# A change to a kernel

A Trainium2 kernel in raw Bass. Each change is traced through the code before it is run; then its result is given, and at the end why.

## The inputs

From the reference program:

~~~python
kernel_name = 'mk_adj_preln_d2_adj_r2_b6f35d'
~~~

The reference program's inputs, by name, type and shape:

~~~text
x: float32 [16, 512, 384]
adj: bool [16, 512, 512]
L0_gnn_W: float32 [12, 384, 32]
L0_gnn_b: float32 [32]
L0_gnn_w_src: float32 [12, 32, 1]
L0_gnn_w_dst: float32 [12, 32, 1]
L0_gnn_H_w: float32 [384, 384]
L0_gnn_H_b: float32 [384]
L1_gnn_Wq: float32 [384, 384]
L1_gnn_bq: float32 [384]
L1_gnn_Wk: float32 [384, 384]
L1_gnn_bk: float32 [384]
L1_gnn_Wv: float32 [384, 384]
L1_gnn_bv: float32 [384]
L1_gnn_Wf: float32 [384, 384]
L1_gnn_bf: float32 [384]
~~~

## The kernel

This version passes the check below. Parts that the changes do not touch are left out, as marked.

~~~python
from contextlib import ExitStack
import concourse.bass as bass
from concourse import mybir
F32, F32R, BF16, U8 = mybir.dt.float32, mybir.dt.float32r, mybir.dt.bfloat16, mybir.dt.uint8
ALU = mybir.AluOpType
ACT = mybir.ActivationFunctionType
AX_X = mybir.AxisListType.X
P = 128
NBATCH, N, D = 16, 512, 384
NT = N // P
KT = D // P
GH, GE = 12, 32
PAIRS = GH // 2
G_RING = 4
AH, AE = 6, 64
APAIRS = AH // 2
EPS = 1e-5
SLOPE = 0.2
NEG = -9.0e15
class Batch:
    def __init__(self, j, c):
        self.j, self.c = j, c
        self.parity = c % 2
    @property
    def index(self):
        return self.j * 2 + self.c
    def half(self):
        return self.j + self.c // 2
class Steps:
    def __init__(self, sem, per_batch):
        self.sem, self.per_batch = sem, per_batch
        self.credit = 2 * per_batch
    def done(self, batch, n):
        return batch.j * (2 * self.per_batch) + ((batch.c + 2) * self.per_batch + n)
class Transfers:
    def __init__(self, sems, count=1):
        self.sems, self.count = sems, count
        self.credit = 16 * count
    def sem(self, batch):
        return self.sems[batch.parity]
    def done(self, batch):
        return batch.half() * (16 * self.count) + 32 * self.count
# ... lines 43 to 47 left out
        att, front, ahead = (Batch(0, c + i) if c + i < NBATCH else None for i in range(3))
        slot(att, front, Batch(0, c - 1) if c > 0 else None, ahead)
    slot(None, None, Batch(0, NBATCH - 1), None)
def dense_slots(slot):
    for c in range(NBATCH + 1):
        att, front, pre = (Batch(0, c + i) if c + i < NBATCH else None for i in range(3))
        slot(att, front, Batch(0, c - 1) if c > 0 else None, pre)
RAW = D + GH + 1
FIRST, SECOND = Batch(0, 0), Batch(0, 1)
# ... lines 57 to 62 left out
LAST = NBATCH - 1
class LayerEnd:
    def __init__(self, nc, ctx):
        def sb(name, shape, dt=F32):
            return ctx.enter_context(nc.sbuf_tensor("a_" + name, shape, dt))
        def sem(name):
            return ctx.enter_context(nc.semaphore("a_" + name))
        def steps(name, per_batch):
            return Steps(sem(name), per_batch)
# ... lines 72 to 77 left out
        self.gate = sb("gate", [P, NT, D])
# ... lines 79 to 93 left out
        self.w_hi = [self.at(f"a_w_hi{i}", [P, KT, D], F32R, i * weight) for i in range(4)]
        self.w_lo = [self.at(f"a_w_lo{i}", [P, KT, D], F32R, (4 + i) * weight) for i in range(4)]
        self.stage = [self.at(f"a_stage{i}", [P, KT, D], F32, (8 + i) * weight) for i in range(2)]
        part = 4 * APAIRS * N
        self.adj8 = self.at("a_adj8", [P, NT, N], U8, 12 * weight)
# ... lines 99 to 109 left out
        self.twice_in = [Steps(sem(f"twice_in{g}"), 32) for g in range(APAIRS)]
        self.mask = [behind(f"a_mask{i}", [P, NT, N], BF16, 3 * part + 2 * i * NT * N) for i in range(2)]
# ... lines 112 to 117 left out
        self.alone_sp, self.alone_dve, self.alone_pool = sem("alone_sp"), sem("alone_dve"), sem("alone_pool")
        self.alone_act = sem("alone_act")
        self.raw_in = Steps(sem("raw_in"), 16)
        self.gate_in = Steps(sem("gate_in"), 16)
        self.h0_in = Steps(sem("h0_in"), 16)
        self.x_in = Steps(sem("x_in"), 16)
# ... lines 124 to 136 stand in the diff
        self.qk_hi = steps("qk_hi", 4 * APAIRS)
        self.qk_lo = steps("qk_lo", 4 * APAIRS)
        self.front_bank = [ctx.enter_context(nc.psum_tensor(f"a_ps_f{i}", [P, 512], F32)) for i in range(2)]
        self.stat_done = steps("stat_done", NT)
        self.mv_done = steps("mv_done", NT)
# ... lines 142 to 146 left out
    def at(self, name, shape, dt, offset):
        assert self.base + offset <= self.end
        return self.nc.alloc_sbuf_tensor_at(name, shape, dt, offset=self.base + offset)
def load_parts(sp, le, parts, b):
# ... lines 151 to 153 left out
    sp.dma_start(le.hmean[:, :], parts["hmean"][b.index, :, :].broadcast_to([P, D])).then_inc(le.hmean_in.sem, 16)
    sp.dma_start(le.gate[:, :, :], parts["gate"][b.index, :, :, :]).then_inc(le.gate_in.sem, 16)
# ... lines 156 to 166 left out
def load_adj(sp, le, adj, f):
    sp.wait_ge(le.mask_done.sem, le.mask_done.done(f, 0))
    sp.sem_inc(le.alone_sp, 1)
    sp.dma_start(le.adj8[:, :, :], adj[f.index, :, :].rearrange("(t p) m -> p t m", p=P)
                 ).then_inc(le.adj_in.sem, 16)
def gather(pool, le, b, t):
# ... lines 173 to 176 left out
    pool.tensor_tensor(num, num, le.rden[:, t].unsqueeze(2).broadcast_to([P, GH, GE]), ALU.mult
                       ).then_inc(le.feat_done.sem, 1)
    pool.wait_ge(le.feat_done.sem, le.feat_done.done(b, 3 * t + 1))
    pool.tensor_tensor(feat, feat, le.bias1[:, :], ALU.add).then_inc(le.feat_done.sem, 1)
    pool.wait_ge(le.feat_done.sem, le.feat_done.done(b, 3 * t + 2))
    pool.wait_ge(le.share_done.sem, le.share_done.done(b, t + 1))
    pool.tensor_tensor(feat, feat, le.guest[:, t], ALU.add).then_inc(le.feat_done.sem, 1)
# ... lines 184 to 194 stand in the diff
    pool.tensor_tensor(le.feat[:, t], le.feat[:, t], le.h0[:, t], ALU.add).then_inc(le.x1_done.sem, 1)
def add_guest(pool, le, b):
    pool.wait_ge(le.x_in.sem, le.x_in.done(b, 16))
    pool.wait_ge(le.hT_ready.sem, le.hT_ready.done(b, 0))
    pool.wait_ge(le.x1_done.sem, le.x1_done.done(b, 2 * NT))
    for t in range(NT):
        pool.tensor_tensor(le.h1[:, t], le.feat[:, t], le.guest[:, t], ALU.add).then_inc(le.x1_done.sem, 1)
# ... lines 202 to 213 left out
def exponential(act, le, b, t):
    act.wait_ge(le.feat_done.sem, le.feat_done.done(b, 3 * t + 3))
    act.activation(le.guest[:, t], le.feat[:, t], ACT.Exp, bias=-1.0).then_inc(le.ex_done.sem, 1)
def norm_relu(act, le, f, tiles=range(NT)):
# ... lines 218 to 222 left out
def weight_hi(act, le, i):
    act.wait_ge(le.weights_in[i], 16)
    act.activation(le.w_hi[i][:, :, :], le.stage[i][:, :, :], ACT.Identity).then_inc(le.const_hi, 1)
def weight_lo(dve, le, i):
    dve.wait_ge(le.const_hi, i + 1)
    dve.tensor_tensor(le.w_lo[i][:, :, :], le.stage[i][:, :, :], le.w_hi[i][:, :, :], ALU.subtract
                      ).then_inc(le.const_lo, 1)
def elu(dve, le, b, t):
    dve.wait_ge(le.ex_done.sem, le.ex_done.done(b, t + 1))
    dve.scalar_tensor_tensor(out=le.feat[:, t], in0=le.guest[:, t], scalar=1.0, in1=le.feat[:, t],
                             op0=ALU.min, op1=ALU.max).then_inc(le.elu_done.sem, 1)
    dve.wait_ge(le.elu_done.sem, le.elu_done.done(b, 2 * t + 1))
    dve.wait_ge(le.h0_in.sem, le.h0_in.done(b, 16))
    dve.scalar_tensor_tensor(out=le.feat[:, t], in0=le.feat[:, t], scalar=-1.0, in1=le.h0[:, t],
                             op0=ALU.add, op1=ALU.subtract).then_inc(le.elu_done.sem, 1)
def norm_stats(dve, le, f, tiles=range(NT)):
# ... lines 239 to 250 left out
    dve.tensor_scalar(le.mv[:, :, 1], le.mv[:, :, 1], EPS, None, ALU.add).then_inc(le.var_eps.sem, 1)
def norm_shift(dve, le, f):
    dve.wait_ge(le.rstd_done.sem, le.rstd_done.done(f, 1))
    dve.wait_ge(le.h1_done.sem, le.h1_done.done(f, 0))
    dve.scalar_tensor_tensor(out=le.shift[:, :], in0=le.mv[:, :, 0], scalar=-1.0, in1=le.rstd[:, :],
                             op0=ALU.mult, op1=ALU.mult).then_inc(le.shift_done.sem, 1)
def first_transpose(pe, le, k):
    if k >= 2:
        pe.wait_ge(le.hi_done.sem, le.hi_done.done(FIRST, k - 1))
        pe.wait_ge(le.lo_done.sem, le.lo_done.done(FIRST, k - 1))
    for t in range(NT):
        pe.wait_ge(le.h1_done.sem, le.h1_done.done(FIRST, t + 1))
        mm = pe.transpose(le.front_bank[k % 2][:, t * P:(t + 1) * P], le.h1[:, t, k * P:(k + 1) * P], le.ident[:, :])
    mm.then_inc(le.hT_ready.sem, 1)
def first_transposed_hi(act, le, k):
    act.wait_ge(le.hT_ready.sem, le.hT_ready.done(FIRST, k + 1))
    act.activation(le.hT_hi[:, k], le.front_bank[k % 2][:, :], ACT.Identity).then_inc(le.hi_done.sem, 1)
def first_transposed_lo(dve, le, k):
    dve.wait_ge(le.hi_done.sem, le.hi_done.done(FIRST, k + 1))
    dve.tensor_tensor(le.hT_lo[:, k], le.front_bank[k % 2][:, :], le.hT_hi[:, k], ALU.subtract
                      ).then_inc(le.lo_done.sem, 1)
# ... lines 272 to 274 left out
def split_hi(act, le, f, n, bank):
    g, i = n // 2, n % 2
    out = (le.q_both, le.k_twice)[i][score_slot(f, g)]
    for a in range(2):
        own = HALF[a]
        act.activation(out[a][own, :], bank[own, :], ACT.Identity, bias=le.b_cols[own, i, g:g + 1]
                       ).then_inc(le.qk_hi.sem, 1)
def split_lo(dve, le, f, n, bank):
# ... lines 283 to 285 left out
    for a in range(2):
        own, to = HALF[a], HALF[1 - a if i == 0 else a]
        dve.wait_ge(le.qk_hi.sem, le.qk_hi.done(f, 2 * n + a + 1))
        dve.scalar_tensor_tensor(out=lo[a][to, :], in0=bank[own, :], scalar=le.b_cols[own, i, g:g + 1],
                                 in1=hi[a][own, :], op0=ALU.add, op1=ALU.subtract).then_inc(le.qk_lo.sem, 1)
def double_keys(act, le, f, g):
    act.wait_ge(le.qk_hi.sem, le.qk_hi.done(f, 4 * g + 4))
# ... lines 293 to 296 left out
def clear_rest(pool, le):
    for slot in le.k_rest:
        for a in range(2):
            pool.memset(slot[a][HALF[1 - a], :].bitcast(F32), 0.0).then_inc(le.rest_clear, 1)
    pool.wait_ge(le.rest_clear, 4)
def first_qk(pe, le, n):
    if n == 0:
        pe.wait_ge(le.hi_done.sem, le.hi_done.done(FIRST, KT))
        pe.wait_ge(le.lo_done.sem, le.lo_done.done(FIRST, KT))
        pe.wait_ge(le.const_lo, 2)
    g, i = n // 2, n % 2
    cols = slice(g * P, (g + 1) * P)
# ... lines 309 to 329 left out
def graph_phase(nc, block, le, stored, x, adj, w, w_src, w_dst, h_w, h_b, parts, g_rows, x1,
                w_q, w_k, w_v, w_f, b_qkv, b_g):
    with ExitStack() as ctx:
        def sb(name, shape, dt=F32):
            return ctx.enter_context(nc.sbuf_tensor("g_" + name, shape, dt))
        def sem(name):
            return ctx.enter_context(nc.semaphore("g_" + name))
        def steps(name, per_batch):
            return Steps(sem(name), per_batch)
# ... lines 339 to 341 left out
        w_hi, w_lo = sb("w_hi", [P, KT, D], F32R), sb("w_lo", [P, KT, D], F32R)
# ... lines 343 to 354 left out
        adj8 = [le.at(f"g_adj8_{i}", [P, NT, N], U8, rest + (5 + i) * row) for i in range(2)]
# ... lines 356 to 368 left out
        gate = sb("gate", [P, NT, D])
# ... lines 370 to 383 left out
        ps_f = [ctx.enter_context(nc.psum_tensor(f"g_ps_f{i}", [P, 512], F32)) for i in range(3)]
# ... lines 385 to 388 left out
        alone_sp, alone_dve, alone_pool = sem("alone_sp"), sem("alone_dve"), sem("alone_pool")
# ... lines 390 to 402 left out
        hi_done = steps("hi_done", KT)
        lo_done = steps("lo_done", KT)
# ... lines 405 to 413 left out
        gate_done = steps("gate_done", NT)
# ... lines 415 to 432 left out
        front_uses = (
# ... lines 434 to 443 left out
        place = {use[0]: n for n, use in enumerate(front_uses)}
        def bank(name, i=0):
            return ps_f[place[(name, i)] % 3]
        def wait_bank(pe, batch, name, i=0):
            n = place[(name, i)] - 3
            for done, count in front_uses[n % len(front_uses)][1:]:
                pe.wait_ge(done.sem, done.done(batch, count if n >= 0 else count - done.per_batch))
# ... lines 451 to 456 left out
        def _(sp):
# ... lines 458 to 469 left out
            for r in range(4):
                for src, at in ((w_src, 0), (w_dst, 32), (w_dst, 64)):
                    cols = flat[GE * r:GE * (r + 1), r + at:r + at + 2 * (P + 4) + 1:P + 4]
# ... lines 473 to 493 left out
            def store_gate(batch):
                sp.wait_ge(gate_done.sem, gate_done.done(batch, NT))
                sp.sem_inc(alone_sp, 1)
                sp.dma_start(parts["gate"][batch.index, :, :, :], gate[:, :, :]).then_inc(gate_out.sem, 16)
# ... lines 498 to 505 left out
            def store_g(batch):
                sp.wait_ge(grow_done.sem, grow_done.done(batch, 1))
                sp.sem_inc(alone_sp, 1)
                sp.dma_start(g_rows[batch.parity, :, :], g_row[0:GH, :]).then_inc(g_out.sem, 16)
                sp.wait_ge(g_out.sem, g_out.done(batch, 16))
                sp.sem_inc(alone_sp, 1)
            def spread_g(batch, pr):
# ... lines 513 to 515 left out
                sp.dma_start(g_all[:, at:at + 2],
                             g_rows[batch.parity, 2 * pr:2 * pr + 2, :].rearrange("(o h) n -> o h n", o=1)
                             .broadcast_to([P, 2, N])).then_inc(g_in[pr].sem, 16)
# ... lines 519 to 528 left out
            def load_weights_qk():
                sp.wait_ge(h2_done.sem, h2_done.done(Batch(0, NBATCH - 1), 2))
                sp.sem_inc(alone_sp, 1)
                sp.wait_ge(h0_out.sem(Batch(0, NBATCH - 1)), h0_out.done(Batch(0, NBATCH - 1)))
# ... lines 533 to 535 left out
            def load_weights_vf():
                sp.wait_ge(hm_done.sem, hm_done.done(Batch(0, NBATCH - 1), 1))
# ... lines 538 to 540 left out
            def slot(att, front, tail, ahead):
# ... lines 542 to 568 left out
                if at in (2, 9):
                    pre = FIRST if at == 2 else SECOND
# ... lines 571 to 580 left out
        def _(pool):
# ... lines 582 to 597 left out
            def slot(att, f, tail, ahead):
# ... lines 599 to 601 left out
                if at == 2:
                    pool.wait_ge(le.consts_in, 16 * 2)
                    pool.tensor_scalar(le.bias1[:, :], le.bias1[:, :], 1.0, None, ALU.add).then_inc(le.bias_made, 1)
# ... lines 605 to 622 left out
        def _(act):
# ... lines 624 to 633 left out
            def weights():
                act.wait_ge(w_in, 16)
                act.activation(w_hi[:, :, :], stage[:, 0], ACT.Identity).then_inc(const_hi, 1)
# ... lines 637 to 656 left out
            def front_transposed(f):
                act.wait_ge(z_ready.sem, z_ready.done(f, 0))
                act.wait_ge(lo_done.sem, lo_done.done(f, 0))
                act.wait_ge(cslo_done.sem, cslo_done.done(f, 0))
                act.wait_ge(cshi_done.sem, cshi_done.done(f, 0))
                for k in range(KT):
                    act.wait_ge(hT_ready.sem, hT_ready.done(f, k + 1))
                    act.activation(hT_hi[:, k], bank("hT", k)[:, :], ACT.Identity,
                                   accum_out=colsum[:, k:k + 1]).then_inc(hi_done.sem, 1)
            def front_colsum(f):
                act.wait_ge(hi_done.sem, hi_done.done(f, KT))
# ... lines 668 to 670 left out
            def front_h(f, *tiles):
                act.wait_ge(thT_ready.sem, thT_ready.done(f, 0))
                act.wait_ge(h2_done.sem, h2_done.done(f, 0))
                for t in tiles:
                    act.wait_ge(h_ready.sem, h_ready.done(f, t + 1))
                    act.activation(th[:, t], bank("h", t)[:, 0:D], ACT.Tanh).then_inc(th_done.sem, 1)
                    act.activation(hs[:, t], bank("h", t)[:, 0:D], ACT.Copy).then_inc(hs_done.sem, 1)
            def front_thT(f):
                act.wait_ge(rows_ready.sem, rows_ready.done(f, 0))
                for k in range(KT):
                    act.wait_ge(thT_ready.sem, thT_ready.done(f, k + 1))
                    act.activation(thT[:, k], bank("thT", k)[:, :], ACT.Copy).then_inc(thT_done.sem, 1)
            def gates(f):
                act.wait_ge(gate_out.sem, gate_out.done(f, 0))
                for t in range(NT):
                    act.wait_ge(z_ready.sem, z_ready.done(f, t + 1))
                    act.activation(gate[:, t], gate_bank(f, t)[:, 0:D], ACT.Tanh, scale=0.5
                                   ).then_inc(gate_done.sem, 1)
            def mean(f):
                act.wait_ge(hmean_out.sem, hmean_out.done(f, 0))
                act.wait_ge(hm_ready.sem, hm_ready.done(f, 1))
                act.activation(hmean[:, :], bank("hm")[:, 0:D], ACT.Copy).then_inc(hm_done.sem, 1)
# ... lines 693 to 711 left out
            def front_qb(f):
# ... lines 713 to 716 left out
                act.activation(qb[f.parity][:, :, :], turned[:, :, 32:76], ACT.Copy).then_inc(qb_done.sem, 1)
# ... lines 718 to 749 left out
            def slot(att, f, tail, ahead):
# ... lines 751 to 778 left out
        def _(pe):
# ... lines 780 to 783 left out
            def split_product(out, pairs, bias=None):
                terms = []
                for a_hi, a_lo, b_hi, b_lo in pairs:
                    terms += [(a_hi, b_hi), (a_hi, b_lo), (a_lo, b_hi)]
                if bias is not None:
                    terms.append(bias)
                for n, (lhs, rhs) in enumerate(terms):
                    mm = pe.matmul(out, lhs, rhs, start=n == 0, stop=n == len(terms) - 1)
                return mm
            def front_transpose(f):
                for k in range(KT):
                    wait_bank(pe, f, "hT", k)
# ... lines 796 to 811 left out
            def front_linear(f, name, tiles, r_hi, r_lo, ready):
                pe.wait_ge(hi_done.sem, hi_done.done(f, KT))
                pe.wait_ge(lo_done.sem, lo_done.done(f, KT))
                if f.index == 0:
                    pe.wait_ge(const_lo, 5 if name == "h" else 8)
                for t in tiles:
# ... lines 818 to 820 left out
                    cols = slice(t * P, (t + 1) * P)
# ... lines 822 to 874 left out
            def slot(att, f, tail, ahead):
# ... lines 876 to 881 left out
                for pr in range(PAIRS):
                    if att is not None:
                        if pr == 0:
                            pe.wait_ge(h2_done.sem, h2_done.done(att, 2))
                        if (att.index, pr) == (0, 1):
                            pe.wait_ge(gate_done.sem, gate_done.done(att, 2))
# ... lines 888 to 907 left out
        def _(dve):
# ... lines 909 to 917 left out
            def weights():
                dve.wait_ge(const_hi, 1)
                dve.tensor_tensor(w_lo[:, :, :], stage[:, 0], w_hi[:, :, :], ALU.subtract).then_inc(const_lo, 1)
# ... lines 921 to 930 left out
            def front_norm(f):
# ... lines 932 to 942 left out
                dve.tensor_scalar(mv[:, :, 1], mv[:, :, 1], EPS, None, ALU.add).then_inc(var_eps.sem, 1)
            def front_shift(f):
                dve.wait_ge(rstd_done.sem, rstd_done.done(f, 1))
                dve.wait_ge(h0_done.sem, h0_done.done(f, 0))
                dve.scalar_tensor_tensor(out=shift[:, :], in0=mv[:, :, 0], scalar=-1.0, in1=rstd[:, :],
                                         op0=ALU.mult, op1=ALU.mult).then_inc(shift_done.sem, 1)
            def front_transposed(f):
                dve.wait_ge(z_ready.sem, z_ready.done(f, 0))
                for k in range(KT):
                    dve.wait_ge(hi_done.sem, hi_done.done(f, k + 1))
                    dve.tensor_tensor(hT_lo[:, k], bank("hT", k)[:, :], hT_hi[:, k], ALU.subtract
                                      ).then_inc(lo_done.sem, 1)
# ... lines 955 to 985 left out
            def front_h2(f):
# ... lines 987 to 990 left out
                dve.tensor_tensor(h2[p][:, :, :, 0:GE],
                                  hs[:, :, :].rearrange("p t (h e) -> p t h e", h=GH),
                                  qb[p][:, :, 32:32 + GH].unsqueeze(3).broadcast_to([P, NT, GH, GE]),
                                  ALU.mult).then_inc(h2_done.sem, 1)
                dve.tensor_copy(h2[p][:, :, :, GE], qb[p][:, :, 32:32 + GH]).then_inc(h2_done.sem, 1)
            def probabilities(b, pr, part):
# ... lines 997 to 1002 left out
                for m in range(2 * part, 2 * part + 2):
                    for a in range(2):
# ... lines 1005 to 1007 left out
                        dve.scalar_tensor_tensor(out=prob[:, n % 8], in0=g_all[:, g_slot(b, pr) + a],
                                                 scalar=qb[p][:, m, h:h + 1], in1=adjT[p][:, m],
                                                 op0=ALU.max, op1=ALU.mult).then_inc(prob_done.sem, 1)
            def finish(b):
# ... lines 1012 to 1018 left out
                dve.tensor_copy(tile[:, :, D + GH], lone[b.parity][:, :]).then_inc(final_done.sem, 1)
# ... lines 1020 to 1023 left out
            def lead(at, pr):
                if at in ELU_PARTS_AT and pr in (3, 5):
                    for b, t in ELU_PARTS_AT[at][pr // 4:pr // 4 + 1]:
                        elu(dve, le, b, t)
                if (at, pr) == (LAST - 1, 1):
                    norm_stats(dve, le, FIRST)
                if (at, pr) == (LAST - 1, 2):
                    norm_shift(dve, le, FIRST)
                if (at, pr) == (LAST, 1):
# ... lines 1033 to 1036 left out
                if at == LAST and pr in (2, 3):
                    first_qk_lo(dve, le, pr - 2)
                if (at, pr) == (LAST, 5):
                    weight_lo(dve, le, 2)
                    weight_lo(dve, le, 3)
            def slot(att, f, tail, ahead):
# ... lines 1043 to 1059 left out
            graph_slots(slot)
def dense_phase(nc, block, le, stored, x, parts, x1, rdn_rows, adj, b_f, out):
    with ExitStack() as ctx:
        def sb(name, shape, dt=F32):
            return ctx.enter_context(nc.sbuf_tensor("a_" + name, shape, dt))
        def sem(name):
            return ctx.enter_context(nc.semaphore("a_" + name))
        def steps(name, per_batch):
            return Steps(sem(name), per_batch)
        ident, w_hi, w_lo, b_cols = le.ident, le.w_hi, le.w_lo, le.b_cols
        h1, hT_hi, hT_lo, mask = le.h1, le.hT_hi, le.hT_lo, le.mask
        assert nc.sbuf_base == le.end
# ... lines 1072 to 1081 left out
        bf_all = sb("bf_all", [P, D])
        res = sb("res", [P, NT, D])
        c_hi = [sb(f"c_hi{i}", [P, APAIRS, N], F32R) for i in range(2)]
        c_lo = [sb(f"c_lo{i}", [P, APAIRS, N], F32R) for i in range(2)]
        def psum(name, dims=(512,)):
            return ctx.enter_context(nc.psum_tensor("a_" + name, [P, *dims], F32))
        ps_s = [psum(f"ps_s{i}") for i in range(2)]
        ps_p = [psum(f"ps_p{i}") for i in range(2)]
        ps_o = psum("ps_o")
        ps_m = psum("ps_m")
        ps_f = le.front_bank
        bf_in, rdn_clear = sem("bf_in"), sem("rdn_clear")
        alone_sp, alone_dve, alone_pool = le.alone_sp, le.alone_dve, le.alone_pool
# ... lines 1095 to 1101 stand in the diff
        v_ready = steps("v_ready", NT)
        v_done = steps("v_done", NT)
        score_ready = steps("score_ready", AH * NT)
        max_done = steps("max_done", AH * NT)
        exp_done = steps("exp_done", AH * NT)
        probT_ready = steps("probT_ready", AH * NT)
        probT_act = steps("probT_act", APAIRS * NT)
        probT_dve = steps("probT_dve", APAIRS * NT)
        av_done = steps("av_done", APAIRS * 2 * NT)
        rdn_done = steps("rdn_done", APAIRS)
        turned_done = steps("turned_done", APAIRS)
        alone_act = le.alone_act
        rdn_out = Steps(sem("rdn_out"), 64 * APAIRS)
        rdn_in = [Steps(sem(f"rdn_in{g}"), 32) for g in range(APAIRS)]
        ctx_done = steps("ctx_done", APAIRS)
        chi_done = steps("chi_done", APAIRS)
# ... lines 1118 to 1158 stand in the diff
                return None
            g = (e - lag) // NT - 1
            batch, g = (att, g) if g >= 0 else (tail, g + APAIRS)
            return None if batch is None else (batch, g)
        def entry_at(att, tail, e, lag):
            n = e - lag
            batch, n = (att, n) if n >= 0 else (tail, n + E)
            return None if batch is None else (batch, n)
        def prob_slot(b, g, t, a):
            return 8 * ((b.parity + g) % 2) + 2 * t + a
# ... lines 1169 to 1171 left out
        def _(sp):
            for s in (res_in, out_stored, rdn_out, *rdn_in):
                sp.sem_inc(s.sem, s.credit)
            sp.dma_start(bf_all[:, :], b_f.rearrange("(o n) -> o n", o=1).broadcast_to([P, D])).then_inc(bf_in, 16)
            store_x1(sp, le, x1, SECOND)
            def load_residual(b):
                if b.index < LAST:
# ... lines 1179 to 1182 left out
                sp.dma_start(sums(b)[:, :, :], x1[b.index, :, :].rearrange("(t p) d -> p t d", p=P)
                             ).then_inc(last_in if b.index == LAST else res_in.sem, 16)
            def store(b):
                sp.wait_ge(res_done.sem, res_done.done(b, NT))
                sp.sem_inc(alone_sp, 1)
                sp.dma_start(out[b.index, :, :].rearrange("(t p) d -> p t d", p=P), res[:, :, :]
                             ).then_inc(out_stored.sem, 16)
            def store_last(b):
                for t in range(NT):
                    sp.wait_ge(res_done.sem, res_done.done(b, t + 1))
                    sp.sem_inc(alone_sp, 1)
                    sp.dma_start(out[b.index, t * P:(t + 1) * P, :], sums(b)[:, t]).then_inc(last_stored, 16)
# ... lines 1195 to 1200 stand in the diff
                    load_residual(tail)
                if att is not None and att.index == LAST:
                    load_residual(att)
# ... lines 1204 to 1211 stand in the diff
            sp.wait_ge(last_stored, 16 * NT)
        @block.gpsimd
        def _(pool):
            pool.sem_inc(res_biased.sem, res_biased.credit)
            def make_mask(f):
# ... lines 1217 to 1232 stand in the diff
                    gather(pool, le, pre, 1)
                if f is not None:
                    norm_rstd(pool, le, f)
                if pre is not None:
                    gather(pool, le, pre, 2)
                    gather(pool, le, pre, 3)
                    half_gate(pool, le, pre)
                if tail is not None and tail.index < LAST:
# ... lines 1241 to 1251 stand in the diff
            pool.wait_ge(stored.raw_out.sem(END), stored.raw_out.done(END))
            pool.wait_ge(bf_in, 16)
            dense_slots(slot)
        @block.scalar
        def _(act):
            for s in (v_done, exp_done, probT_act, chi_done):
                act.sem_inc(s.sem, s.credit)
            def front_transposed(f, k):
                act.wait_ge(qk_ready.sem, qk_ready.done(f, 0))
                act.wait_ge(lo_done.sem, lo_done.done(f, 0))
                act.wait_ge(hT_ready.sem, hT_ready.done(f, k + 1))
                act.activation(hT_hi[:, k], bank("hT", k)[:, :], ACT.Identity).then_inc(hi_done.sem, 1)
            def front_qk(f, n):
                act.wait_ge(score_ready.sem, score_ready.done(f, 8 * (n // 2 - 1)))
                act.wait_ge(qk_lo.sem, qk_lo.done(f, 2 * n + 2 - 8))
                act.wait_ge(qk_ready.sem, qk_ready.done(f, n + 1))
                split_hi(act, le, f, n, bank("qk", n))
            def values(f, t):
                act.wait_ge(av_done.sem, av_done.done(f, -2 * E))
                act.wait_ge(v_ready.sem, v_ready.done(f, t + 1))
                act.activation(v[f.parity][:, t], bank("v", t)[:, 0:D], ACT.Copy).then_inc(v_done.sem, 1)
# ... lines 1273 to 1278 left out
            def spread_rdn(b, g):
# ... lines 1280 to 1283 left out
                for a in range(2):
                    act.dma_start(rdn_all[g % 2][HALF[a], :],
                                  rdn_rows[g, NT * a:NT * (a + 1), :].rearrange("(o t) n -> o (t n)", o=1)
                                  .broadcast_to([AE, N])).then_inc(rdn_in[g].sem, 16)
            def context_hi(b, g):
                act.wait_ge(ctx_done.sem, ctx_done.done(b, g + 1))
                act.wait_ge(f_ready.sem, f_ready.done(b, -NT))
                act.activation(c_hi[b.parity][:, g], context[:, :], ACT.Identity, bias=b_cols[:, 2, g:g + 1]
                               ).then_inc(chi_done.sem, 1)
            def exponentials(b, e, a):
# ... lines 1294 to 1297 left out
                act.wait_ge(rdn_done.sem, rdn_done.done(b, g - APAIRS + 1))
# ... lines 1299 to 1304 left out
            def fronts(att, f, e):
                if att is not None:
                    for n in OWN_QK_AT.get(e, ()):
                        front_qk(att, n)
                    for t in V_AT.get(e, ()):
                        values(att, t)
                if f is not None:
                    for k in TRANSPOSE_AT.get(e, ()):
                        front_transposed(f, k)
                    for n in NEXT_QK_AT.get(e, ()):
                        front_qk(f, n)
            def slot(att, f, tail, pre):
                for e in range(E):
# ... lines 1318 to 1321 left out
                    turned = entry_at(att, tail, e, NT)
# ... lines 1323 to 1330 left out
                        context_hi(*pair)
                    for step, lag in ((store_rdn, 1), (spread_rdn, 2)):
                        pair = pair_at(att, tail, e, lag)
                        if pair is not None:
                            step(*pair)
# ... lines 1336 to 1343 stand in the diff
            dense_slots(slot)
        @block.tensor
        def _(pe):
            for s in (v_ready, score_ready, probT_ready, av_done, f_ready):
                pe.sem_inc(s.sem, s.credit)
            def split_product(out, pairs):
                terms = []
                for a_hi, a_lo, b_hi, b_lo in pairs:
                    terms += [(a_hi, b_hi), (a_hi, b_lo), (a_lo, b_hi)]
                for n, (lhs, rhs) in enumerate(terms):
# ... lines 1354 to 1360 stand in the diff
                                      h1[:, t, k * P:(k + 1) * P], ident[:, :])
                mm.then_inc(hT_ready.sem, 1)
            def front_qk(f, n):
# ... lines 1364 to 1370 stand in the diff
                              [(w_hi[i][:, k, cols], w_lo[i][:, k, cols], hT_hi[:, k], hT_lo[:, k])
                               for k in range(KT)]).then_inc(qk_ready.sem, 1)
            def values(f, t):
                if f.index == 0 and t == 0:
                    pe.wait_ge(le.const_lo, 4)
                wait_bank(pe, f, "v", t)
                cols = slice(t * P, (t + 1) * P)
                split_product(bank("v", t)[:, 0:D],
                              [(hT_hi[:, k, cols], hT_lo[:, k, cols], w_hi[2][:, k], w_lo[2][:, k])
                               for k in range(KT)]).then_inc(v_ready.sem, 1)
            def scores(b, e):
                g, t = e // NT, e % NT
                if t == 0:
                    pe.wait_ge(qk_hi.sem, qk_hi.done(b, 4 * g + 4))
                    pe.wait_ge(qk_lo.sem, qk_lo.done(b, 4 * g + 4))
                    pe.wait_ge(le.twice_in[g].sem, le.twice_in[g].done(b, 32))
                cols = slice(t * P, (t + 1) * P)
                at = score_slot(b, g)
                for a in range(2):
                    pe.wait_ge(max_done.sem, max_done.done(b, 2 * e + a - 1))
                    q = le.q_both[at][a][:, cols]
# ... lines 1392 to 1394 left out
            def turn_prob(b, n):
# ... lines 1396 to 1398 left out
                for a, evacuated in enumerate((probT_act, probT_dve)):
# ... lines 1400 to 1404 left out
            def attend(b, n):
                g, m = n // NT, n % NT
                if m == 0:
                    pe.wait_ge(ctx_done.sem, ctx_done.done(b, g))
                    pe.wait_ge(v_done.sem, v_done.done(b, NT))
                for a, evacuated in enumerate((probT_act, probT_dve)):
                    h = 2 * g + a
                    pe.wait_ge(evacuated.sem, evacuated.done(b, n + 1))
                    pe.matmul(ps_o[64 * a:64 * a + AE, :], v[b.parity][:, m, AE * h:AE * (h + 1)],
                              probT[:, 2 * (n % 2) + a], start=m == 0, stop=m == NT - 1
                              ).then_inc(av_done.sem, 1)
            def project_pairs(b, t, pairs):
                pe.wait_ge(chi_done.sem, chi_done.done(b, pairs[-1] + 1))
                pe.wait_ge(clo_done.sem, clo_done.done(b, pairs[-1] + 1))
                cols = slice(t * P, (t + 1) * P)
                c = b.parity
                for k in pairs:
                    for m, (lhs, rhs) in enumerate(((c_hi[c][:, k, cols], w_hi[3][:, k]),
                                                    (c_hi[c][:, k, cols], w_lo[3][:, k]),
                                                    (c_lo[c][:, k, cols], w_hi[3][:, k]))):
                        mm = pe.matmul(out_bank(b, t)[:, 0:D], lhs, rhs, start=k == 0 and m == 0,
                                       stop=k == APAIRS - 1 and m == 2)
                if pairs[-1] == APAIRS - 1:
# ... lines 1428 to 1433 stand in the diff
                    project_pairs(b, t, range(APAIRS - 1, APAIRS))
# ... lines 1435 to 1464 stand in the diff
                        for n in NEXT_QK_AT.get(e, ()):
                            front_qk(f, n)
            pe.wait_ge(stored.raw_done.sem, stored.raw_done.done(END, 2 * PAIRS))
            pe.wait_ge(le.rest_clear, 4)
            dense_slots(slot)
        @block.vector
        def _(dve):
            for s in (max_done, probT_dve, rdn_done, turned_done, ctx_done, clo_done, res_done):
                dve.sem_inc(s.sem, s.credit)
            def front_transposed(f, k):
                dve.wait_ge(qk_ready.sem, qk_ready.done(f, 0))
                dve.wait_ge(hi_done.sem, hi_done.done(f, k + 1))
                dve.tensor_tensor(hT_lo[:, k], bank("hT", k)[:, :], hT_hi[:, k], ALU.subtract
                                  ).then_inc(lo_done.sem, 1)
            def front_qk(f, n):
                dve.wait_ge(score_ready.sem, score_ready.done(f, 8 * (n // 2 - 1)))
                split_lo(dve, le, f, n, bank("qk", n))
            def row_max(b, e, a):
                g, t = e // NT, e % NT
# ... lines 1484 to 1490 stand in the diff
                                         in1=mask[b.parity][:, t],
                                         scale=-1.0 / AE ** 0.5, scalar=3.0e38, op0=ALU.add, op1=ALU.min,
                                         accum_out=neg_max[:, h, t:t + 1]).then_inc(max_done.sem, 1)
            def evacuate(b, n):
# ... lines 1495 to 1505 left out
            def scale_context(b, g):
# ... lines 1507 to 1510 left out
                dve.tensor_tensor(context[:, :], ps_o[:, :], rdn_all[g % 2][:, :], ALU.mult).then_inc(ctx_done.sem, 1)
            def context_lo(b, g):
                dve.wait_ge(chi_done.sem, chi_done.done(b, g + 1))
                dve.wait_ge(ctx_done.sem, ctx_done.done(b, g + 1))
                dve.wait_ge(f_ready.sem, f_ready.done(b, -NT))
                dve.scalar_tensor_tensor(out=c_lo[b.parity][:, g], in0=context[:, :], scalar=b_cols[:, 2, g:g + 1],
                                         in1=c_hi[b.parity][:, g], op0=ALU.add, op1=ALU.subtract
# ... lines 1518 to 1524 stand in the diff
                    for n in OWN_QK_AT.get(e, ()):
                        front_qk(att, n)
                if f is not None:
                    for k in TRANSPOSE_AT.get(e, ()):
                        front_transposed(f, k)
                    for n in NEXT_QK_AT.get(e, ()):
                        front_qk(f, n)
            def slot(att, f, tail, pre):
                for e in range(E):
# ... lines 1534 to 1536 left out
                    if tail is not None and e in RESIDUAL_AT:
                        residual(tail, RESIDUAL_AT[e])
                    fronts(att, f, e - 1)
                    turned = entry_at(att, tail, e, NT)
                    if turned is not None:
                        evacuate(*turned)
                    for step, lag in ((invert, 0), (scale_context, 4), (context_lo, 5)):
                        pair = pair_at(att, tail, e, lag)
                        if pair is not None:
                            step(*pair)
                    if f is not None:
                        if e in STATS_AT:
# ... lines 1549 to 1556 stand in the diff
            dve.memset(rdn[:, :], 0.0).then_inc(rdn_clear, 1)
            dve.wait_ge(rdn_clear, 1)
            dense_slots(slot)
def build(nc, x, adj, g_w, g_b, g_w_src, g_w_dst, g_h_w, g_h_b,
          w_q, w_k, w_v, w_f, b_qkv, b_f, out):
    def scratch(name, shape):
        return nc.dram_tensor(name, shape, F32, kind="Internal").ap()
    parts = {
        "h0": scratch("h0_scratch", [NBATCH, P, NT, D]),
        "gate": scratch("gate_scratch", [NBATCH, P, NT, D]),
# ... lines 1567 to 1570 left out
    rdn_rows = scratch("rdn_rows_scratch", [APAIRS, 2 * NT, P])
    g_rows = scratch("g_rows_scratch", [2, GH, N])
    with ExitStack() as ctx:
        def sem(name):
            return ctx.enter_context(nc.semaphore("g_" + name))
        def steps(name, per_batch):
            return Steps(sem(name), per_batch)
        le, stored = LayerEnd(nc, ctx), Parts(sem, steps)
# ... lines 1579 to 1605 left out
~~~

## The check

Each version is built for the chip and then run in the instruction-level simulator with its race detector on. The run must end, and the outputs must be finite and agree with the reference within bounds. A version can fail by a data race, a semaphore race, a deadlock, NaN or inf, wrong values, a read of memory that it has not written, or a refusal by the build. The simulator fills memory that was never written with NaN and refuses most reads of bytes that still belong to an earlier tile. The race detector takes semaphore waits and drains, with what follows from them, as order. Queue order serves between TensorE's matmuls and transposes, except in the row-tile case below; on another engine it does not order a compute instruction's write after an earlier compute instruction's read, whatever the distance. It also counts as data races, when nothing orders them, two engines on one PSUM bank and 32-partition quadrant, reads included; two matmuls from different row tiles of one tiling mode into one bank and quadrant; and two Pool instructions in which different Q7 cores both read or both write the same 16 partitions, the cores being counted from each operand's start partition. A wait on an engine's compute instruction covers its earlier compute instructions. Most reads of SBUF or PSUM bytes last written under another tensor's name are refused, padding included.

## Change 1, to the kernel above

~~~diff
--- before.py
+++ after.py
@@ -124,13 +124,13 @@
         self.hmean_in = Steps(sem("hmean_in"), 16)
         self.x1_out = Steps(sem("x1_out"), 16)
         self.adj_in = Steps(sem("adj_in"), 16)
-        self.gate_done = steps("gate_done", 1)
+        self.gate_done = steps("gate_done", NT)
         self.share_done = steps("share_done", NT)
         self.feat_done = steps("feat_done", 3 * NT)
         self.ex_done = steps("ex_done", NT)
         self.elu_done = steps("elu_done", 2 * NT)
         self.x1_done = steps("x1_done", 3 * NT)
-        self.mask_done = steps("mask_done", 1)
+        self.mask_done = steps("mask_done", NT)
         self.hi_done = steps("hi_done", KT)
         self.lo_done = steps("lo_done", KT)
         self.qk_ready = steps("qk_ready", 2 * APAIRS)
@@ -184,11 +184,10 @@
 def half_gate(pool, le, b):
     pool.wait_ge(le.gate_in.sem, le.gate_in.done(b, 16))
     pool.sem_inc(le.alone_pool, 1)
-    pool.tensor_scalar(le.gate[:, :, :], le.gate[:, :, :], 0.5, 0.5, ALU.mult, ALU.add
-                       ).then_inc(le.gate_done.sem, 1)
+    for t in range(NT):
+        pool.tensor_scalar(le.gate[:, t], le.gate[:, t], 0.5, 0.5, ALU.mult, ALU.add).then_inc(le.gate_done.sem, 1)
 def blend(pool, le, b, t):
-    if t == 0:
-        pool.wait_ge(le.gate_done.sem, le.gate_done.done(b, 1))
+    pool.wait_ge(le.gate_done.sem, le.gate_done.done(b, t + 1))
     pool.wait_ge(le.elu_done.sem, le.elu_done.done(b, 2 * t + 2))
     pool.tensor_tensor(le.feat[:, t], le.feat[:, t], le.gate[:, t], ALU.mult).then_inc(le.x1_done.sem, 1)
     pool.wait_ge(le.x1_done.sem, le.x1_done.done(b, 2 * t + 1))
@@ -1095,7 +1094,7 @@
         hT_ready, h1_done = le.hT_ready, le.h1_done
         mask_done = le.mask_done
         res_in = Steps(sem("res_in"), 16)
-        res_biased = steps("res_biased", 1)
+        res_biased = steps("res_biased", NT)
         out_stored = Steps(sem("out_stored"), 16)
         last_in, last_stored = sem("last_in"), sem("last_stored")
         hi_done, lo_done, qk_ready, qk_hi, qk_lo = le.hi_done, le.lo_done, le.qk_ready, le.qk_hi, le.qk_lo
@@ -1118,41 +1117,55 @@
         clo_done = steps("clo_done", APAIRS)
         f_ready = steps("f_ready", NT)
         res_done = steps("res_done", NT)
-        front_uses = (
-            [(("hT", k), (hi_done, k + 1), (lo_done, k + 1)) for k in range(KT)]
-            + [(("qk", n), (qk_hi, 2 * n + 2), (qk_lo, 2 * n + 2)) for n in range(2 * (APAIRS - 1))]
-            + [(("v", t), (v_done, t + 1)) for t in range(NT)]
-            + [(("qk", n), (qk_hi, 2 * n + 2), (qk_lo, 2 * n + 2)) for n in range(2 * (APAIRS - 1), 2 * APAIRS)]
-        )
-        place = {use[0]: n for n, use in enumerate(front_uses)}
+        def qk_use(n):
+            return ("qk", n), (qk_hi, 2 * n + 2), (qk_lo, 2 * n + 2)
+        def v_use(t):
+            return ("v", t), (v_done, t + 1)
+        def hT_use(k):
+            return ("hT", k), (hi_done, k + 1), (lo_done, k + 1)
+        def out_use(t):
+            return ("out", t), (res_done, t + 1)
+        OWN, NEXT, PREVIOUS = 0, 1, -1
+        ring_uses = [
+            (OWN, qk_use(2)), (OWN, qk_use(3)), (OWN, v_use(0)), (OWN, v_use(1)), (OWN, v_use(2)),
+            (OWN, qk_use(4)), (OWN, qk_use(5)), (OWN, v_use(3)),
+            (NEXT, hT_use(0)), (NEXT, hT_use(1)), (PREVIOUS, out_use(0)), (NEXT, hT_use(2)), (PREVIOUS, out_use(1)),
+            (NEXT, qk_use(0)), (NEXT, qk_use(1)), (PREVIOUS, out_use(2)), (PREVIOUS, out_use(3)), (NEXT, qk_use(1)),
+        ]
+        ring = [*le.front_bank, ps_m]
+        assert len(ring_uses) % len(ring) == 0
+        place = {}
+        for n, (_, use) in enumerate(ring_uses):
+            place.setdefault(use[0], n)
         def bank(name, i):
-            return ps_f[place[(name, i)] % 2]
-        def wait_bank(pe, batch, name, i):
-            n = place[(name, i)]
-            last = n - 2 if n >= 2 else max(m for m in range(len(front_uses)) if m % 2 == n)
-            for done, count in front_uses[last][1:]:
-                pe.wait_ge(done.sem, done.done(batch, count if n >= 2 else count - done.per_batch))
+            return ring[place[(name, i)] % len(ring)]
+        def wait_bank(pe, att, name, i):
+            n = place[(name, i)] - len(ring)
+            slot = att if n >= 0 else Batch(att.j, att.c - 1)
+            whose, use = ring_uses[n]
+            for done, count in use[1:]:
+                pe.wait_ge(done.sem, done.done(Batch(slot.j, slot.c + whose), count))
         E = APAIRS * NT
         def sums(b):
             return le.h0 if b.index == LAST else res
         last_banks = [ps_s[0], ps_s[1], ps_f[0], ps_f[1]]
         def out_bank(b, t):
-            return last_banks[t] if b.index == LAST else ps_m
-        V_AT = {2: (0, 1), 3: (2, 3)}
-        OWN_QK_AT = {0: (2,), 1: (3,), 4: (4,), 5: (5,)}
-        NEXT_QK_AT = {8: (0,), 9: (1,)}
+            return last_banks[t] if b.index == LAST else bank("out", t)
+        V_AT = {2: (0,), 3: (1, 2), 5: (3,)}
+        OWN_QK_AT = {1: (2, 3), 4: (4,), 5: (5,)}
+        NEXT_QK_AT = {9: (0, 1)}
         TRANSPOSE_AT = {6: (0, 1), 7: (2,)}
-        PROJECT_AT = {6: 0, 7: 1, 10: 2, 11: 3}
-        RESIDUAL_AT = {7: 0, 8: 1, 11: 2}
-        LAST_RESIDUAL_AT = {11: 3}
+        PROJECT_AT = {7: 0, 8: 1, 10: 2, 11: 3}
+        RESIDUAL_AT = {8: 0, 9: 1}
+        LAST_RESIDUAL_AT = {10: 2, 11: 3}
         OWN_DOUBLE_AT = {2: 1, 6: 2}
         NEXT_DOUBLE_AT = {10: 0}
-        STATS_AT = {0: (0, 1), 2: (2, 3)}
-        SHIFT_AT = 3
-        NORM_AT = {4: (0, 1), 5: (2, 3)}
-        SHARE_AT = {1: (0, 1), 2: (2, 3)}
-        EXP_AT = (2, 3, 5, 6)
-        ELU_AT = (3, 4, 6, 7)
+        STATS_AT = {0: (0, 1), 1: (2, 3)}
+        SHIFT_AT = 2
+        NORM_AT = {3: (0, 1), 4: (2, 3)}
+        SHARE_AT = {1: (0, 1, 2, 3)}
+        EXP_AT = {3: (0, 1), 5: (2,), 8: (3,)}
+        ELU_AT = {4: (0, 1), 6: (2,), 9: (3,)}
         END = Batch(0, NBATCH - 1)
         def pair_at(att, tail, e, lag):
             if (e - lag) % NT:
@@ -1195,6 +1208,8 @@
             def slot(att, f, tail, pre):
                 if pre is not None:
                     load_parts(sp, le, parts, pre)
+                if tail is not None and tail.index > 0:
+                    store(Batch(tail.j, tail.c - 1))
                 if f is not None:
                     load_adj(sp, le, adj, f)
                 if tail is not None and tail.index < LAST:
@@ -1204,8 +1219,6 @@
                 if pre is not None:
                     load_x(sp, le, x, pre)
                     store_x1(sp, le, x1, pre)
-                if tail is not None and tail.index < LAST:
-                    store(tail)
             dense_slots(slot)
             store_last(END)
             sp.wait_ge(out_stored.sem, out_stored.done(Batch(0, NBATCH - 2), 16))
@@ -1217,16 +1230,17 @@
                 pool.wait_ge(le.adj_in.sem, le.adj_in.done(f, 16))
                 pool.wait_ge(max_done.sem, max_done.done(f, -AH * NT))
                 pool.sem_inc(alone_pool, 1)
-                pool.tensor_scalar(mask[f.parity][:, :, :], le.adj8[:, :, :], -NEG, NEG, ALU.mult, ALU.add
-                                   ).then_inc(mask_done.sem, 1)
+                for t in range(NT):
+                    pool.tensor_scalar(mask[f.parity][:, t], le.adj8[:, t], -NEG, NEG, ALU.mult, ALU.add
+                                       ).then_inc(mask_done.sem, 1)
             def add_bias(b):
                 if b.index == LAST:
                     pool.wait_ge(last_in, 16)
                 else:
                     pool.wait_ge(res_in.sem, res_in.done(b, 16))
-                pool.tensor_tensor(sums(b)[:, :, :], sums(b)[:, :, :],
-                                   bf_all[:, :].unsqueeze(1).broadcast_to([P, NT, D]), ALU.add
-                                   ).then_inc(res_biased.sem, 1)
+                pool.sem_inc(alone_pool, 1)
+                for t in range(NT):
+                    pool.tensor_tensor(sums(b)[:, t], sums(b)[:, t], bf_all[:, :], ALU.add).then_inc(res_biased.sem, 1)
             def slot(att, f, tail, pre):
                 if pre is not None:
                     gather(pool, le, pre, 0)
@@ -1241,11 +1255,14 @@
                     add_bias(tail)
                 if att is not None and att.index == LAST:
                     add_bias(att)
+                if pre is not None:
+                    blend(pool, le, pre, 0)
+                    blend(pool, le, pre, 1)
                 if f is not None:
                     make_mask(f)
                 if pre is not None:
-                    for t in range(NT):
-                        blend(pool, le, pre, t)
+                    blend(pool, le, pre, 2)
+                    blend(pool, le, pre, 3)
                     add_guest(pool, le, pre)
             make_mask(FIRST)
             add_guest(pool, le, SECOND)
@@ -1336,8 +1353,8 @@
                     if pre is not None:
                         for t in SHARE_AT.get(e, ()):
                             lone_share(act, le, pre, t)
-                        if e in EXP_AT:
-                            exponential(act, le, pre, EXP_AT.index(e))
+                        for t in EXP_AT.get(e, ()):
+                            exponential(act, le, pre, t)
                     if f is not None and e in NORM_AT:
                         norm_relu(act, le, f, NORM_AT[e])
             act.wait_ge(stored.raw_out.sem(END), stored.raw_out.done(END))
@@ -1354,7 +1371,7 @@
                     mm = pe.matmul(out, lhs, rhs, start=n == 0, stop=n == len(terms) - 1)
                 return mm
             def front_transpose(f, k):
-                wait_bank(pe, f, "hT", k)
+                wait_bank(pe, Batch(f.j, f.c - 1), "hT", k)
                 for t in range(NT):
                     pe.wait_ge(h1_done.sem, h1_done.done(f, t + 1))
                     mm = pe.transpose(bank("hT", k)[:, t * P:(t + 1) * P],
@@ -1364,7 +1381,7 @@
                 if n == 0:
                     pe.wait_ge(hi_done.sem, hi_done.done(f, KT))
                     pe.wait_ge(lo_done.sem, lo_done.done(f, KT))
-                wait_bank(pe, f, "qk", n)
+                wait_bank(pe, f if n >= 2 else Batch(f.j, f.c - 1), "qk", n)
                 g, i = n // 2, n % 2
                 cols = slice(g * P, (g + 1) * P)
                 split_product(bank("qk", n)[:, :],
@@ -1428,6 +1445,7 @@
                     mm.then_inc(f_ready.sem, 1)
             def project_last(b):
                 pe.wait_ge(max_done.sem, max_done.done(b, AH * NT))
+                pe.wait_ge(res_done.sem, res_done.done(Batch(b.j, b.c - 1), NT))
                 for t in range(NT):
                     project_pairs(b, t, range(APAIRS - 1))
                 for t in range(NT):
@@ -1435,30 +1453,32 @@
             def project(b, t):
                 pe.wait_ge(chi_done.sem, chi_done.done(b, APAIRS))
                 pe.wait_ge(clo_done.sem, clo_done.done(b, APAIRS))
-                pe.wait_ge(res_done.sem, res_done.done(b, t))
+                wait_bank(pe, Batch(b.j, b.c + 1), "out", t)
                 cols = slice(t * P, (t + 1) * P)
                 c = b.parity
-                split_product(ps_m[:, 0:D], [(c_hi[c][:, k, cols], c_lo[c][:, k, cols], w_hi[3][:, k], w_lo[3][:, k])
+                split_product(out_bank(b, t)[:, 0:D], [(c_hi[c][:, k, cols], c_lo[c][:, k, cols], w_hi[3][:, k], w_lo[3][:, k])
                                              for k in range(KT)]).then_inc(f_ready.sem, 1)
             def slot(att, f, tail, pre):
                 for e in range(E):
                     if att is not None:
                         scores(att, e)
+                    if e % 2 == 0:
+                        for lag in (NT + 2, NT + 1):
+                            entry = entry_at(att, tail, e, lag)
+                            if entry is not None:
+                                attend(*entry)
                     entry = entry_at(att, tail, e, NT)
                     if entry is not None:
                         turn_prob(*entry)
-                    entry = entry_at(att, tail, e, NT + 1)
-                    if entry is not None:
-                        attend(*entry)
                     if tail is not None and att is not None and e in PROJECT_AT:
                         project(tail, PROJECT_AT[e])
                     if att is None and e == NT:
                         project_last(tail)
                     if att is not None:
+                        for n in OWN_QK_AT.get(e, ()):
+                            front_qk(att, n)
                         for t in V_AT.get(e, ()):
                             values(att, t)
-                        for n in OWN_QK_AT.get(e, ()):
-                            front_qk(att, n)
                     if f is not None:
                         for k in TRANSPOSE_AT.get(e, ()):
                             front_transpose(f, k)
@@ -1484,7 +1504,7 @@
                 h = 2 * g + a
                 dve.wait_ge(score_ready.sem, score_ready.done(b, 2 * e + a + 1))
                 if e == 0:
-                    dve.wait_ge(mask_done.sem, mask_done.done(b, 1))
+                    dve.wait_ge(mask_done.sem, mask_done.done(b, NT))
                 dve.wait_ge(probT_ready.sem, probT_ready.done(b, 8 * (g - 1)))
                 dve.sem_inc(alone_dve, 1)
                 dve.tensor_tensor_reduce(out=prob[:, prob_slot(b, g, t, a)], in0=ps_s[a][:, :],
@@ -1518,7 +1538,7 @@
                                          ).then_inc(clo_done.sem, 1)
             def residual(b, t):
                 dve.wait_ge(f_ready.sem, f_ready.done(b, t + 1))
-                dve.wait_ge(res_biased.sem, res_biased.done(b, 1))
+                dve.wait_ge(res_biased.sem, res_biased.done(b, t + 1))
                 dve.tensor_tensor(sums(b)[:, t], out_bank(b, t)[:, 0:D], sums(b)[:, t], ALU.add).then_inc(res_done.sem, 1)
             def fronts(att, f, e):
                 if att is not None:
@@ -1549,8 +1569,9 @@
                             norm_stats(dve, le, f, STATS_AT[e])
                         if e == SHIFT_AT:
                             norm_shift(dve, le, f)
-                    if pre is not None and e in ELU_AT:
-                        elu(dve, le, pre, ELU_AT.index(e))
+                    if pre is not None:
+                        for t in ELU_AT.get(e, ()):
+                            elu(dve, le, pre, t)
                     if tail is not None and e in LAST_RESIDUAL_AT:
                         residual(tail, LAST_RESIDUAL_AT[e])
             dve.wait_ge(stored.raw_out.sem(END), stored.raw_out.done(END))
~~~

### Trace

1. The diff, hunk by hunk.
 - `le.gate_done` and `le.mask_done` go from 1 to NT=4 steps per batch.
 - `half_gate` and `blend` work per tile on `le.gate`.
 - `res_biased` becomes NT steps.
 - `front_uses` over two banks becomes `ring_uses` (18 entries) over three, `front_bank[0]`, `front_bank[1]`, `ps_m`. `out_bank` and `wait_bank` are new, and the schedule tables move.
 - SP `store` moves to the next slot.
 - `make_mask` and `add_bias` are per tile, and the `blend` calls surround `make_mask`.
 - ACT and DVE use dicts for `EXP_AT` and `ELU_AT`.
 - PE: batch arguments of `wait_bank`, an added wait in `project_last`, the ring wait in `project`, attends paired on even e, OWN_QK before V.
 - DVE: `row_max` waits for NT masks; `residual` waits for t+1.

2. Gate, mask and bias counts. `blend` waits `gate_done.done(b, t + 1)` and Pool increments once per tile, so t=3 is met by the fourth. `row_max` waits `mask_done.done(b, NT)`, the last of four. `load_adj` waits `mask_done.done(f, 0)`, all of the previous batch's tiles. `residual` t waits tile t of the bias. Every new Pool instruction starts at partition 0 on SBUF operands, so each Q7 core keeps its own 16 partitions, and PSUM is not touched. These close.

3. Ring places, bank = place % 3: qk2 0, qk3 1, v0 2, v1 3 (bank 0), v2 4 (1), qk4 5 (2), qk5 6 (0), v3 7 (1), hT0 8 (2), hT1 9 (0), out0 10 (1), hT2 11 (2), out1 12 (0), qk0 13 (1), qk1 14 (2), out2 15 (0), out3 16 (1). Entry 17 repeats qk1, and `setdefault` keeps 14. PE order by e: qk2, qk3 at 1; v0 at 2; v1, v2 at 3; qk4 at 4; qk5, v3 at 5; hT0, hT1 at 6; out0 then hT2 at 7; out1 at 8; qk0, qk1 at 9; out2 at 10; out3 at 11. That matches the ring.

4. Middle trip, att=5, tail=4, f=6. `project(4, 1)` passes Batch 5; place 12, n=9, which is hT1 with NEXT, so batch 6: `hi_done` and `lo_done` of batch 6, count 2. Those come from the transposes at e=6. Bank 0 was indeed last used by hT1. qk0 of batch 6 (13) waits n=10, out0 of batch 4, via `res_done`. v0 of batch 5 (2) waits index 17, qk1 of batch 5. All are the true previous users.

5. First trip, att=0, tail None: does qk0 of batch 1 at e=9 race with v3 of batch 0 on bank 1? Its wait is `res_done` of batch -1, value (−1+2)·4+1=5, below the credit of 8, so it orders nothing. But PE's `attend(0, 0)` at e=6 has already run `pe.wait_ge(v_done.sem, v_done.done(b, NT))`, so ACT's read of v3 is over. For qk2 and qk3 of batch 1 at slot 1, the last users are hT1 and qk0 of batch 1. `scores` at e=0 waits qk_hi and qk_lo 4 of batch 1, and hT1 was waited for by `front_qk` n=0. For slot 0, `scores(att, 0)` waits likewise for the first two qk's. No race is found there.

6. Paired attends. At e=6: n=0 and 1; e=8: 2, 3; e=10: 4, 5; tail at e=0: 6, 7; e=2: 8, 9; e=4: 10, 11. `probT` holds two entries (`2 * (n % 2) + a`). At odd e the evacuation of entry e-4 needs entry e-6 consumed, and it was attended at e-1. At even e it is attended just before. `scale_context` at e=4 and 8 follows the group's last attend on PE. The inner waits of `turn_prob` and `evacuate` are left out.

7. Last trips: does every `whose=NEXT` wait have a producer? At c=15 `dense_slots` gives att=15, front=None, tail=14. PE runs `if tail is not None and att is not None and e in PROJECT_AT: project(tail, PROJECT_AT[e])`, so `project(14, t)` for t=0..3.
 - t=0, e=7: place 10, n=7, v3 OWN: `v_done` of batch 15, count 4. Met.
 - t=1, e=8: place 12, n=9, hT1 NEXT: slot is Batch(0, 15), batch is Batch(0, 16). `hi_done.done` = (16+2)·3+2 = 56.

8. What can `hi_done` reach? Credit is 2·3=6. Batch 0 adds 3 (`first_transposed_hi`), and batches 1 to 15 add 3 each in dense `front_transposed`, which is guarded by `if f is not None`. The total is 6+48 = 54. The line that issues the credit is left out, but `first_transposed_lo` waits `hi_done.done(FIRST, k + 1)` = 7, 8, 9 for the first three increments, which fixes the credit at 6. So 56 is never reached. `wait_bank` has no guard for an index past LAST: `pe.wait_ge(done.sem, done.done(Batch(slot.j, slot.c + whose), count))`. The `lo_done` wait of 56 fails alike. t=3 (place 16, n=13, qk0 NEXT) would ask `qk_hi` for 18·12+2=218 against 24+192=216.

9. Consequence: PE stops at e=8 of slot 15. `turn_prob` for later entries, `f_ready` of (14, 1) and the END scores never come. DVE stops at `residual(14, 1)` on `f_ready`. SP's `store(14)` waits `res_done` of batch 14, and the final `out_stored` wait stays unmet. No other engine increments `hi_done`, so nothing releases PE. The removed wait, `res_done.done(b, t)`, had no such future batch.

10. Remaining places. SP's `store(tail-1)` stands before `load_residual(tail)`; for c=2 it stores batch 0, whose residuals finish in slot 1. Pool's `blend` 0 and 1 need `elu` at DVE e=4, which does not depend on `make_mask(f)` of the same slot. `project_last` waits `res_done` of batch 14 before using `ps_f`, but is never reached.

11. Weighing: the races looked for on slots 0 to 14 close on printed waits, chiefly `v_done` in `attend` and `qk_hi`/`qk_lo` in `scores`. The wait for batch 16's transposes is certain to be unsatisfiable on every schedule. The forecast is a hang in slot 15.

Verdict before the run: it deadlocks (chance of passing: 3 in 100).

### Result

The version deadlocked.

~~~text
DeadlockException: Deadlock detected!
simulate(): machine quiescent with 5 timeline(s) still parked — deadlock:
  Core 0: PE is stuck at I-23675 (EventSemaphore, just before kernel.py:1371): a_hi_done (Sem130) is 54 and must be >= 56. Everything found on this core that adds to it has run; ACT I-16535 (Activation, kernel.py:1280) is the last in program order.
  Core 0: PL is stuck at I-28231 (EventSemaphore, just after kernel.py:1243): barrier_Pool_Activation_PE_DVE_SP_gather (Sem96) is 0 and must be >= 4. ACT I-28222 (Drain, just after kernel.py:1308) would add 1, but comes 51 instructions after I-16753, where ACT is stuck; 3 more instructions would add to it.
  Core 0: DVE is stuck at I-28125 (EventSemaphore, just before kernel.py:1510): a_score_ready (Sem216) is 426 and must be >= 427. PE I-23687 (Matmult, kernel.py:1410) would add 1, but comes 11 instructions after I-23675, where PE is stuck; 5 more instructions would add to it.
  Core 0: SP is stuck at I-11775 (EventSemaphore, just before kernel.py:1201): a_res_done (Sem233) is 65 and must be >= 68. DVE I-28133 (TensorTensor, kernel.py:1542) would add 1, but comes 7 instructions after I-28125, where DVE is stuck; 6 more instructions would add to it.
  Core 0: ACT is stuck at I-16753 (EventSemaphore, just before kernel.py:1316): a_max_done (Sem217) is 426 and must be >= 427. DVE I-28613 (ISA, kernel.py:1510) would add 1, but comes 2 instructions after I-28125, where DVE is stuck; 5 more instructions would add to it.
~~~

## Trying a fix

Steps 7 and 8 found this: `a_hi_done` is 54 and must be >= 56, the `hT1` count of absent batch 16. Step 8's `qk0` demand for `out3` is the same slip. `wait_bank` must step back to each bank's last existing user.

~~~diff
--- before.py
+++ after.py
@@ -1144,4 +1144,7 @@
             slot = att if n >= 0 else Batch(att.j, att.c - 1)
             whose, use = ring_uses[n]
+            while Batch(slot.j, slot.c + whose).index > LAST:
+                n -= len(ring)
+                whose, use = ring_uses[n]
             for done, count in use[1:]:
                 pe.wait_ge(done.sem, done.done(Batch(slot.j, slot.c + whose), count))
~~~

In slot 15, `out1` steps from place 9 to 6, `qk5` of batch 15, whose `qk_hi` and `qk_lo` counts are reachable at 216. `out3` steps from 13 to 10, `out0` of batch 14, already released by `residual`. Other waits stay unchanged, and no place goes negative by stepping. The remaining risk is a fault in slot 16 or a race that the deadlock hid, for instance around the moved `store` or its left-out waits. Chance of passing: 79 in 100.

The patched version passed the check.

The run confirms that PE passes slot 15 and that every moved bank wait still has an order the check accepts; the patched version was not run on a chip. The patch cures the fault. It waits for the bank's last existing user, adds no wait, and gives up no overlap or part of the change. Its step for `out3` was not run apart from the one for `out1`. No other printed `wait_bank` call reaches a batch past `LAST`.

## Why change 1 failed

The rule comes from the code: a wait must name a count that some instruction reaches. The ring table names each bank's previous user for a steady slot, but an entry marked `NEXT` has no producer when the attention batch is the last one, because the dense transposes run only under `if f is not None`. Before the change, `project` waited for `res_done.done(b, t)`, a count of its own batch. A chip would hang too: the Trainium skill's page on debugging hangs lists unsatisfiable semaphore waits as a cause.

The trace in hindsight. The forecast was right and reached the real cause. Steps 7 and 8 decided it, and their counts recount correctly, those for `out3` included. The failing run never reached that later wait.

Step 9 is false in "DVE stops at `residual(14, 1)` on `f_ready`". DVE is parked on `a_score_ready`, 426 against 427; 427 − 17·24 = 19 = 2·9+0+1, the `row_max` of e = 9, which comes before that residual. The same step's "the END scores never come" is too wide: END is batch 15, and its scores of e = 0 to 8 were issued, so only those from e = 9 on are missing. Step 1 calls `out_bank` and `wait_bank` new, but the diff shows both in the earlier version; their bodies were rewritten.

Step 6 left the inner waits of `turn_prob` and `evacuate` open. The patched version, which keeps the paired attends, settles them for the simulator. No second fault was named, and the run of the patched version showed none.

To carry over. When a wait is derived from a cyclic table of bank uses whose entries belong to the previous, current or next batch, evaluate it in the last slot and compare each count with the credit plus all increments, since uses of a batch past the end never happen.
